# A change to a kernel

A Trainium2 kernel in raw Bass. Each change is traced through the code before it is run; then its result is given, and at the end why.

## The inputs

From the reference program:

~~~python
kernel_name = 'mk_xattn_ffn_d2_seqx_r8_9e25c6'
~~~

The reference program's inputs, by name, type and shape:

~~~text
x: float32 [4, 256, 128]
ctx_768: float32 [4, 256, 96]
L0_xattn_Wq: float32 [128, 128]
L0_xattn_bq: float32 [128]
L0_xattn_Wk: float32 [96, 128]
L0_xattn_bk: float32 [128]
L0_xattn_Wv: float32 [96, 128]
L0_xattn_bv: float32 [128]
L0_ffn_gate_w: float32 [64, 128]
L0_ffn_gate_b: float32 [64]
L0_ffn_w1: float32 [64, 88, 128]
L0_ffn_w2: float32 [64, 128, 88]
L0_ffn_w3: float32 [64, 88, 128]
L0_ffn_ws1: float32 [176, 128]
L0_ffn_ws2: float32 [128, 176]
L0_ffn_ws3: float32 [176, 128]
L1_xattn_Wq: float32 [128, 128]
L1_xattn_bq: float32 [128]
L1_xattn_Wk: float32 [128, 96]
L1_xattn_bk: float32 [128]
L1_xattn_Wv: float32 [128, 96]
L1_xattn_bv: float32 [128]
L1_xattn_Wo: float32 [128, 128]
L1_xattn_bo: float32 [128]
L1_ffn_Wr: float32 [128, 8]
L1_ffn_W1: float32 [8, 128, 512]
L1_ffn_b1: float32 [8, 512]
L1_ffn_W2: float32 [8, 512, 128]
L1_ffn_b2: float32 [8, 128]
~~~

## The kernel

This version passes the check below. Parts that the changes do not touch are left out, as marked.

~~~python
from contextlib import ExitStack
import concourse.bass as bass
from concourse import mybir
F32 = mybir.dt.float32
F32R = mybir.dt.float32r
BF16 = mybir.dt.bfloat16
F16 = mybir.dt.float16
I32 = mybir.dt.int32
U32 = mybir.dt.uint32
ALU = mybir.AluOpType
ACT = mybir.ActivationFunctionType
X = mybir.AxisListType.X
P = 128
T = 1024
NC = T // P
NB = 4
TB = T // NB
# ... lines 18 to 21 left out
SI = 2 * I0
GE = 8
# ... lines 24 to 26 left out
NH, HD = 16, 8
PARTS_Q = (0, 1, 2, 0, 1, 2, 0, 1)
PARTS_K = (0, 0, 0, 1, 1, 1, 2, 2)
# ... lines 30 to 35 left out
RING0 = 3
WCOLS = GE * (SI + P)
# ... lines 38 to 48 left out
ROUTER_BANK, ROUTER_BANK_T, SUM_BANK = (1, 7), (0, 7), (7, 1, 2)
LAST_CHUNKS = ((0, 4), (4, 2), (6, 2))
TILE0 = NB * NH
def rows_at(q):
# ... lines 53 to 59 stand in the diff
    return P * NF if QS[q][1] is not None else ROWS1
SCALE1 = 1.0 / float(HD) ** 0.5
E1, F1 = 8, 512
RING1 = 3
CAP1 = int(T * 1.25 / E1)
NF = F1 // P
SPARSE = (3, 4, 5, 6)
# ... lines 67 to 73 stand in the diff
QS = DENSE_FIRST + [(e, None) for e in SPARSE] + DENSE_LAST
NQ, Q0 = len(QS), len(DENSE_FIRST)
ND = E1 - NS
NT = NQ * NF
SLOTS = LAG + 64 + NT + 2
A_WQ0, A_WQ1, A_WO1, A_GATE, A_WS1, A_WS3, A_WR, A_END = 0, 128, 256, 384, 448, 624, 800, 808
B_BQ0, B_BQ1, B_B1, B_B2, B_END = 0, 1, 2, 34, 42
def view(ap, *dims):
    return bass.AP(ap.tensor, ap.offset, [list(ap.ap[0])] + [list(d) for d in dims])
def build(nc, x_in, ctx_in, packa_in, packc_in, bias_in, gateb_in, bo_in, ws2_in, w13_in, w2_in,
          ew1_in, ew2_in, out):
    with ExitStack() as ctx:
        def sb(name, shape, dt=F32):
            return ctx.enter_context(nc.sbuf_tensor(name, shape, dt))
        def sem(name):
            return ctx.enter_context(nc.semaphore(name))
        def sems(name, n):
            return [sem(f"{name}{i}") for i in range(n)]
# ... lines 92 to 96 left out
        iota_i = sb("iota_i", [P, E0], I32)
# ... lines 98 to 101 left out
        selw = sb("selw", [3 * E1, E1, P], BF16)
        x = sb("x", [P, NC, P])
        ctxT = sb("ctxT", [P, T])
# ... lines 105 to 114 left out
        xn = sb("xn", [P, NC, XW])
        xnT = sb("xnT", [P, T])
        big = sb("big", [P, NH * T // 2])
        pbuf = sb("pbuf", [P, 2, NC * GS], BF16)
        work = pbuf[:, :, :].rearrange("p a n -> p (a n)").bitcast(F32)
        qkbuf, vbuf = sb("qkbuf", [P, 2, T]), sb("vbuf", [P, NC, P])
        qbuf, kbuf = qkbuf[:, 0, :], qkbuf[:, 1, :]
        frbuf = sb("frbuf", [P, 5120], F32R)
        splits = sb("splits", [P, RING1 * 4 * F1], F32R)
        ew = sb("ew", [P, RING1, 2, F1])
# ... lines 125 to 145 left out
        def w13(e):
            at = (e // GE) % RING0 * WCOLS + (e % GE) * SI
            return big[:, at:at + SI]
        def w2(e):
            at = (e // GE) % RING0 * WCOLS + GE * SI + (e % GE) * P
            return big[0:I0, at:at + P]
        parts = sb("parts", [P, 3, T], BF16)
        xb = ctxT[:, :].rearrange("p (a s) -> p a s", a=2)
        PTs = splits[:, 0:4 * T].rearrange("p (j t) -> p j t", j=4)
        wslot = sb("wslot", [P, 3, NPAIR])
        slot_token = sb("slot_token", [P, 3, NPAIR], U32)
        token_f = sb("token_f", [P, NPAIR])
        token_i = sb("token_i", [P, NC, 2], I32)
# ... lines 159 to 166 left out
        ks = sb("ks", [P, NH, T], BF16)
# ... lines 168 to 175 left out
        xTh, xTl = frbuf[:, 0:T], frbuf[:, T:2 * T]
        SPLIT = 4 * F1
        def expert_split(e, i):
            at = e % RING1 * SPLIT + i * F1
            return splits[:, at:at + F1]
        XS = NS * 3 * XW
        xs = big[:, 0:XS].rearrange("p (r a w) -> p r a w", r=NS, a=3)
        xsT = sb("xsT", [P, 2, ROWS1], F32R)
        ysT = big[:, XS:XS + 2 * ROWS1].rearrange("p (r s) -> p r s", r=2)
        yrow = ctxT[:, 0:6 * P].rearrange("p (r a d) -> p r a d", r=2, a=3)
        ysum = ks[:, 0:4, :].rearrange("p h t -> p (h t)").bitcast(F32).rearrange(
            "p (k c d) -> p k c d", k=2, c=NC)
        zrow = vbuf[:, 0:2, :].rearrange("p c d -> p (c d)")[:, 0:XW]
        act = work[:, 0:4 * 512].rearrange("p (r n) -> p r n", r=4)
        NA = 3
        acth = frbuf[:, 2 * T:2 * T + NA * 512].rearrange("p (r n) -> p r n", r=NA)
        actl = frbuf[:, 2 * T + NA * 512:2 * T + 2 * NA * 512].rearrange("p (r n) -> p r n", r=NA)
# ... lines 193 to 195 left out
        rp, rtop, ridxf, wtok, wres = (
            sres[:, :, :].rearrange("p c e -> p (c e)")[:, i * NC * E1:(i + 1) * NC * E1]
            .rearrange("p (c e) -> p c e", c=NC) for i in range(5))
        ridx = sb("ridx", [P, NC, 8], U32)
        roh = sb("roh", [P, NC, 2, E1], BF16)
        rkeep = sres[:, :, :].rearrange("p c e -> p (c e)")[:, 5 * NC * E1:7 * NC * E1].rearrange(
            "p (c k e) -> p c k e", c=NC, k=2)
        rtv, rsum = sb("rtv", [P, NC, 2]), sb("rsum", [P, NC])
        row_i, didx = sb("row_i", [P, 2, NC], I32), sb("didx", [P, NC, 2], U32)
        soff_i, soff = sb("soff_i", [P, 2, NS], I32), sb("soff", [P, 2, NS])
        splace = sres[:, :, :].rearrange("p c e -> p (c e)")[:, 7 * NC * E1:7 * NC * E1 + 8 * NS].rearrange(
            "p (c k e) -> p c k e", c=4, k=2)
        ssum = sres[:, :, :].rearrange("p c e -> p (c e)")[:, 7 * NC * E1 + 8 * NS:7 * NC * E1 + 8 * NS + 8
                                                         ].rearrange("p (c k) -> p c k", c=4)
        wparts = sb("wparts", [P, NC, 3, E1], BF16)
        wT = biased[0:3 * E1, :, :].rearrange("p c e -> p (c e)")[:, 0:T // 2].bitcast(BF16)
        disp_dram = nc.dram_tensor("dispatched", [NS * ROWS1, XW], F32, kind="Internal").ap()
        y_dram = nc.dram_tensor("returned", [2 * T, P], F32, kind="Internal").ap()
        xn_dram = nc.dram_tensor("normalised", [T, P], F32, kind="Internal").ap()
        kscratch = nc.dram_tensor("k_parts", [NCOMB, P, T], BF16, kind="Internal").ap()
        qscratch = nc.dram_tensor("q_parts", [NB, 3, P, TB], BF16, kind="Internal").ap()
        ld_x, ld_ctx, ld_wq0, ld_packa, ld_packc, ld_small = (
            sem("ld_x"), sem("ld_ctx"), sem("ld_wq0"), sem("ld_packa"), sem("ld_packc"),
            sem("ld_small"))
        ld_w0, ld_w1 = sems("ld_w0_", RING0), sems("ld_w1_", RING1)
        c_row, c_all = sem("c_row"), sem("c_all")
        dve_step, pool_step = sem("dve_step"), sem("pool_step")
        ln_var, ln_rstd, ln_out, ln_tps, ln_tsb = (
            sem("ln_var"), sem("ln_rstd"), sem("ln_out"), sem("ln_tps"), sem("ln_tsb"))
        k0_ps, k0_sb, v0_ps, v0_sb = sem("k0_ps"), sem("k0_sb"), sem("v0_ps"), sem("v0_sb")
        k1_ps, k1_hi, k1_res, k1_mid, k1_lo = (
            sem("k1_ps"), sem("k1_hi"), sem("k1_res"), sem("k1_mid"), sem("k1_lo"))
        v1_ps, v1_sb, kd_out, ks_in = sem("v1_ps"), sem("v1_sb"), sem("kd_out"), sem("ks_in")
        q0_ps, q0_sb, s0_ps, m0_sb, p0_sb = (
            sem("q0_ps"), sem("q0_sb"), sem("s0_ps"), sem("m0_sb"), sem("p0_sb"))
        t0_ps, t0_sb, o0_ps, x1_sb = sem("t0_ps"), sem("t0_sb"), sem("o0_ps"), sem("x1_sb")
        g_ps, g_sub, g_exp, g_score, g_sel, g_rank, g_parts = (
            sem("g_ps"), sem("g_sub"), sem("g_exp"), sem("g_score"), sem("g_sel"), sem("g_rank"),
            sem("g_parts"))
        sh_ps, sh_sil, sh_sb, sh_out = sem("sh_ps"), sem("sh_sil"), sem("sh_sb"), sem("sh_out")
        e_P, e_W, e_id, e_xb, e_xgT, e_T, e_PTa, e_PTv = (
            sem("e_P"), sem("e_W"), sem("e_id"), sem("e_xb"), sem("e_xgT"), sem("e_T"), sem("e_PTa"), sem("e_PTv"))
        xn_out, e_xg = sem("xn_out"), sems("e_xg", 2)
        e_H, e_sil, e_gv, e_gTp, e_gT = (
            sem("e_H"), sem("e_sil"), sem("e_gv"), sem("e_gTp"), sem("e_gT"))
        e_Y, e_yh, e_yl, e_comb = sem("e_Y"), sem("e_yh"), sem("e_yl"), sem("e_comb")
        z_sb, z_T, x2_sb = sem("z_sb"), sem("z_T"), sem("x2_sb")
        q1_ps, q1_f, q1_hi, q1_res, q1_mid, q1_lo = (
            sem("q1_ps"), sem("q1_f"), sem("q1_hi"), sem("q1_res"), sem("q1_mid"), sem("q1_lo"))
        qd_out, qs_in, nm_in = sem("qd_out"), sems("qs_in", NB), sems("nm_in", 2 * NB)
        a_zero, a_S, a_max, a_nmp, a_nmTp, a_nmT, a_ST, a_exp = (
            sem("a_zero"), sem("a_S"), sem("a_max"), sem("a_nmp"), sem("a_nmTp"), sem("a_nmT"),
            sem("a_ST"), sem("a_exp"))
        a_O, a_oun, a_oT, a_on, a_onTp, a_onT, a_out, x3_sb = (
            sem("a_O"), sem("a_oun"), sem("a_oT"), sem("a_on"), sem("a_onTp"), sem("a_onT"),
            sem("a_out"), sem("x3_sb"))
        r_x, r_ps, r_sub, r_exp, r_oh, r_rank, r_wp, r_wTp, r_wT = (
            sem("r_x"), sem("r_ps"), sem("r_sub"), sem("r_exp"), sem("r_oh"), sem("r_rank"),
            sem("r_wp"), sem("r_wTp"), sem("r_wT"))
# ... lines 255 to 265 stand in the diff
        def chunk(c):
            return slice(c * P, (c + 1) * P)
        def batch(b):
            return slice(b * TB, (b + 1) * TB)
        LN_CHUNKS = ([range(0, 4), range(4, 8)] * 2 + [range(2 * b, 2 * b + 2) for b in range(NB)]
# ... lines 271 to 280 left out
        def tail_chunk(step, e):
            for c in range(NC):
                if TAIL_LAST[c][step] == e if c in TAIL_LAST else (
                        NH * (c // 2) + TAIL_AT[step] + TAIL_STEP * (c % 2) == e):
                    return c
# ... lines 286 to 291 stand in the diff
                at = g % RING0 * WCOLS
                es = slice(g * GE, (g + 1) * GE)
                sp.dma_start(big[:, at:at + GE * SI].rearrange("p (e i) -> p e i", e=GE),
                             w13_in[:, es, :]).then_inc(ld_w0[g % RING0], 16)
                sp.dma_start(big[0:I0, at + GE * SI:at + WCOLS].rearrange("p (e d) -> p e d", e=GE),
                             w2_in[:, es, :]).then_inc(ld_w0[g % RING0], 16)
            def expert_weights(e):
                sp.dma_start(ew[:, e % RING1, 0, :], ew1_in[:, e, :]).then_inc(ld_w1[e % RING1], 16)
                sp.dma_start(ew[:, e % RING1, 1, :].rearrange("p (f d) -> p f d", f=NF),
                             ew2_in[:, e, :, :]).then_inc(ld_w1[e % RING1], 16)
# ... lines 302 to 308 left out
            for g in range(RING0):
                group_weights(g)
            for part, done in enumerate((k1_hi, k1_mid, k1_lo)):
                sp.wait_ge(done, 2)
                at, n = PARTS_K.index(part), PARTS_K.count(part)
                sp.dma_start(kscratch[at:at + n].rearrange("i p t -> p i t"),
                             view(parts[:, part, :], (0, n), (1, T))).then_inc(kd_out, 16)
            for h2 in range(2):
                sp.wait_ge(ln_out, 3 + h2)
                sp.dma_start(xn_dram.rearrange("(c p) d -> p c d", p=P)[:, 4 * h2:4 * h2 + 4, :],
                             xn[:, 4 * h2:4 * h2 + 4, 0:P]).then_inc(xn_out, 16)
            sp.wait_ge(kd_out, 48)
            sp.wait_ge(xn_out, 32)
            stacked = kscratch.rearrange("i (d h) t -> (i d) h t", d=HD)
# ... lines 323 to 336 stand in the diff
                    sp.wait_ge(e_xgT, NG)
                expert_weights(e)
            def queries_stacked(b):
                sp.wait_ge(q1_hi, b + 1)
# ... lines 341 to 346 left out
                rows = qscratch[b].rearrange("j (d h) t -> (j d) h t", d=HD)
                for i in range(0, NCOMB, 3):
                    n = min(3, NCOMB - i)
                    sp.dma_start(qs[i * HD:(i + n) * HD, b, :, :], rows[0:n * HD]
# ... lines 351 to 358 left out
            queries_stacked(0)
            queries_stacked(1)
            sp.wait_ge(c_all, 1 + NB)
            for k in range(2 * NB):
# ... lines 363 to 387 stand in the diff
            sp.wait_ge(st_out, 16 * len(LAST_CHUNKS))
        @block.gpsimd
        def _(pool):
            steps = [0]
            def chained(ins):
                steps[0] += 1
                ins.then_inc(pool_step, 1)
                pool.wait_ge(pool_step, steps[0])
# ... lines 396 to 411 left out
            pool.tensor_scalar(iota_s[:, :], iota_e[:, :], 1.0, None, ALU.add).then_inc(c_all, 1)
# ... lines 413 to 422 left out
            pool.wait_ge(ln_rstd, 2)
            pool.iota(token_i[:, :, 0], pattern=[[P, NC]], base=0, channel_multiplier=0)
            chained(pool.iota(token_i[:, :, 1], pattern=[[0, NC]], base=0, channel_multiplier=1))
# ... lines 426 to 433 stand in the diff
            for part in range(3):
                chained(pool.affine_select(
                    out=selw[:, :, :], in_=selw[:, :, :], compare_op=ALU.not_equal, fill=1.0,
                    base=-E1 * part, pattern=[[-1, E1], [0, P]], channel_multiplier=1))
# ... lines 438 to 445 left out
            for h2 in range(2):
# ... lines 447 to 450 left out
                                           in1=sparts[:, cs, :, 0], op=ALU.subtract))
                chained(pool.tensor_copy(sparts[:, cs, :, 1], sres[:, cs, :]))
                pool.tensor_tensor(out=sparts[:, cs, :, 2], in0=sres[:, cs, :],
# ... lines 454 to 461 stand in the diff
                if g >= 2:
                    pool.wait_ge(e_xgT, g - 1)
                for j in range(NPAIR):
                    pool.indirect_dma_start(
                        out=xg[:, g % 2, j, :], out_offset=None, in_=xn_dram,
                        in_offset=bass.IndirectOffsetOnAxis(
                            ap=slot_token[:, g % 3, j:j + 1], axis=0)).then_inc(e_xg[g % 2], 16)
            ones_pair = 0x3F803F80
            chained(pool.memset(ks[KROWS:KROWS + 3, :, :].bitcast(I32), ones_pair))
# ... lines 471 to 483 left out
            pool.tensor_tensor(out=x[:, :, :], in0=x[:, :, :], in1=view(bo[:, :], (0, NC), (1, P)),
                               op=ALU.add).then_inc(x2_sb, 1)
# ... lines 486 to 495 left out
            def split_weights(e, i):
                high, low, split = expert_split(e, 2 * i), expert_split(e, 2 * i + 1), (f_w1, f_w2)[i]
                pool.wait_ge(ld_w1[e % RING1], 32 * (e // RING1 + 1))
                if e >= RING1:
                    pool.wait_ge((f_H, f_Y)[i], NF * (1 + max(
                        q for q in range(NQ) if QS[q][0] == e - RING1)))
                chained(pool.tensor_copy(high, ew[:, e % RING1, i, :]))
                pool.tensor_tensor(out=low, in0=ew[:, e % RING1, i, :], in1=high.bitcast(F32),
                                   op=ALU.subtract).then_inc(split, 1)
            def dispatch_rows(h2):
# ... lines 506 to 531 stand in the diff
                maxima_parts(k)
                if k < 2 * RING1:
                    split_weights(k // 2, k % 2)
            power(8)
            dispatch_rows(0)
# ... lines 537 to 555 stand in the diff
            a.dma_start(packc[:, :, :], packc_in).then_inc(ld_packc, 16)
            for h2 in range(2):
                a.wait_ge(k0_ps, h2 + 1)
                a.copy(k0T[:, half(h2)], bank[h2][:, :]).then_inc(k0_sb, 1)
# ... lines 560 to 572 left out
            def norm_transposed(step):
                a.wait_ge(ln_tps, step + 1)
                at, n = LN_CHUNKS[step][0] * P, len(LN_CHUNKS[step]) * P
                a.copy(xnT[:, at:at + n], bank[LN_BANK[step]][:, 0:n]).then_inc(ln_tsb, 1)
# ... lines 577 to 669 left out
            for i in (5, 6):
                a.copy(bank[i][:, :], view(zero[:, :], (0, 512))).then_inc(a_zero, 1)
            for s in range(SLOTS):
# ... lines 673 to 678 left out
                for h2 in range(2):
# ... lines 680 to 685 left out
                    if e == ROUTER_WT[h2]:
                        a.wait_ge(r_wTp, h2 + 1)
                        a.copy(wT[:, half(h2)], bank[ROUTER_BANK_T[h2]][0:3 * E1, :].bitcast(
# ... lines 689 to 702 left out
                if c is not None:
# ... lines 704 to 706 left out
                if not 0 <= n < NT:
                    continue
                q, f = n // NF, n % NF
                expert, w = QS[q][0], width(q)
# ... lines 711 to 715 left out
                    a.wait_ge(f_Y, n - NA + 1)
                a.activation(acth[:, n % NA, 0:w], bank[n % 3][:, 0:w], ACT.Gelu,
                             bias=bias).then_inc(f_hi, 1)
                if n >= 4:
# ... lines 720 to 725 stand in the diff
                return pe.matmul(out_, lhsT, rhs, start=start, stop=stop, skip_group_check=True)
            pe.wait_ge(ld_ctx, 16)
            pe.wait_ge(ld_packc, 16)
            pe.wait_ge(c_row, 1)
# ... lines 730 to 741 left out
            def norm_transposes(step):
# ... lines 743 to 747 left out
                for i, c in enumerate(LN_CHUNKS[step]):
                    ins = pe.transpose(bank[LN_BANK[step]][:, chunk(i)], xn[:, c, 0:P], ident[:, :])
# ... lines 750 to 820 left out
            def two_batches(tokens, i):
                return view(tokens[:, batch(i)], (2 * TB, 2), (1, TB))
# ... lines 823 to 845 left out
            def combine(g, b=None):
                pe.wait_ge(e_PTa, 2 * (g + 1))
                pe.wait_ge(e_PTv, 2 * (g + 1))
                for i in range(2) if b is None else [b % 2]:
                    for y, ready in ((yh, e_yh), (yl, e_yl)):
                        pe.wait_ge(ready, g + 1)
                        for j in range(NPAIR):
                            if b is None:
# ... lines 854 to 857 left out
                            ins = mm(out_, y[:, j, :], slots, start=False,
                                     stop=(g == NG - 1 and j == NPAIR - 1 and y is yl))
# ... lines 860 to 870 left out
            def hidden(g):
                pe.wait_ge(e_xb, g + 1)
                pe.wait_ge(ld_w0[g % RING0], 32 * (g // RING0 + 1))
# ... lines 874 to 1011 left out
            def output_transposes(c):
# ... lines 1013 to 1018 left out
                for g4 in range(4):
                    at = g4 * TB + i * P
                    ins = pe.transpose(bank[4][:, chunk(g4)], oun[:, at:at + P], ident[:, :])
                ins.then_inc(a_oT, 1)
            def normed_transposes(c):
                pe.wait_ge(a_on, c + 1)
                if 1 <= c < NC - 1:
                    pe.wait_ge(x3_sb, c)
# ... lines 1027 to 1033 left out
            def router_logits(h2):
# ... lines 1035 to 1037 left out
                for c in range(4 * h2, 4 * h2 + 4):
                    ins = mm(bank[ROUTER_BANK[h2]][:, c * E1:(c + 1) * E1], xnT[:, chunk(c)],
                             packa[:, A_WR:A_WR + E1])
                ins.then_inc(r_ps, 1)
            def router_ranks(h2):
                pe.wait_ge(r_oh, h2 + 1)
                for c in range(4 * h2, 4 * h2 + 4):
                    o = bank[ROUTER_BANK[h2]][:, c * 2 * E1:(c + 1) * 2 * E1]
# ... lines 1046 to 1051 left out
            def router_transposes(h2):
                pe.wait_ge(r_wp, h2 + 1)
                for c in range(4 * h2, 4 * h2 + 4):
                    ins = pe.transpose(
                        bank[ROUTER_BANK_T[h2]][0:3 * E1, :].bitcast(BF16)[:, chunk(c)],
                        wparts[:, c, :, :].rearrange("p k e -> p (k e)"), identb[:, :])
                ins.then_inc(r_wTp, 1)
            def ffn_hidden(n):
                q, f = n // NF, n % NF
                e, h2 = QS[q]
                if f == 0:
                    pe.wait_ge(f_w1, e + 1)
                    if h2 is None:
                        pe.wait_ge(xs_sb, q - Q0 + 1)
# ... lines 1066 to 1074 left out
                if h2 is None:
                    xh, xl = xsT[:, 0, :], xsT[:, 1, :]
                else:
                    xh, xl = xTh[:, half(h2)], xTl[:, half(h2)]
                o = bank[n % 3][:, 0:width(q)]
                mm(o, wh, xh, stop=False)
                mm(o, wh, xl, start=False, stop=False)
                mm(o, wl, xh, start=False).then_inc(f_H, 1)
            def ffn_out(n):
                q, f = n // NF, n % NF
                e, w = QS[q][0], width(q)
                if n == 0:
                    pe.wait_ge(a_exp, NB * NH)
                if n == NF:
                    pe.wait_ge(x3_sb, NC)
                if f == 0 and q >= 2:
                    pe.wait_ge(f_yw, q - 1)
                if f == 0:
                    pe.wait_ge(f_w2, e + 1)
# ... lines 1094 to 1100 left out
            def weight_rows(q):
                e, h2 = QS[q]
# ... lines 1103 to 1105 left out
                    pe.wait_ge(a_oun, 2 * NB)
                else:
                    pe.wait_ge(f_wbc, dq - 1)
                if q >= Q0:
# ... lines 1110 to 1116 stand in the diff
                    pe.wait_ge(xs_sb, j)
                for a, n in enumerate((P, P, REST1)):
                    ins = pe.transpose(bank[7][:, a * P:a * P + n], xs[0:n, j, a, 0:P],
                                       ident[0:n, 0:n])
                ins.then_inc(xs_ps, 1)
            def returned_transposes(j):
                pe.wait_ge(f_yw, Q0 + j + 1)
                pe.wait_ge(f_wbc, 2 * S0)
                if j >= 2:
                    pe.wait_ge(y_sc, j - 1)
                for a, n in enumerate((P, P, REST1)):
                    ins = pe.transpose(bank[5 + j % 2][0:n, chunk(a)],
                                       ysT[:, j % 2, a * P:a * P + n], ident[:, :])
                ins.then_inc(y_ps, 1)
            def sum_transposes(i):
                first, n = LAST_CHUNKS[i]
                pe.wait_ge(f_acc, 2 * (ND - 1) - 1 + i)
                if i == 0:
                    pe.wait_ge(xs_sb, NS)
# ... lines 1136 to 1141 left out
            for s in range(SLOTS):
# ... lines 1143 to 1150 left out
                if 0 <= n < NT:
                    ffn_hidden(n)
                for name in ("normed transposes", "output", "transposes"):
                    c = tail_chunk(name, e)
                    if c is not None:
                        tail_steps[name](c)
                for h2 in range(2):
                    for at, step in ((NORM_T, norm_transposes), (ROUTER_LOGITS, router_logits),
                                     (ROUTER_RANKS, router_ranks),
                                     (ROUTER_T, router_transposes)):
                        if e == at[h2]:
                            step(8 + h2 if step is norm_transposes else h2)
# ... lines 1163 to 1166 left out
                for q in range(NQ):
                    if n == rows_at(q) and QS[q][1] is not None:
                        weight_rows(q)
                for j in range(NS):
                    if n == sparse_at(j, XT_AT):
                        dispatched_transposes(j)
                if 2 <= n < NT + 2:
                    ffn_out(n - 2)
                for j in range(NS):
                    if n == sparse_at(j, YT_AT):
                        returned_transposes(j)
            for i in range(len(LAST_CHUNKS)):
                sum_transposes(i)
        @block.vector
        def _(v):
            steps = [0]
            def chained(ins):
                steps[0] += 1
                ins.then_inc(dve_step, 1)
                v.wait_ge(dve_step, steps[0])
            def statistics(step):
# ... lines 1188 to 1194 left out
                v.tensor_scalar(veps[:, cs[0]:cs[-1] + 1], mv[:, cs[0]:cs[-1] + 1, 1], EPS, None,
                                ALU.add).then_inc(ln_var, 1)
            def normalise(step):
# ... lines 1198 to 1200 left out
                for c in LN_CHUNKS[step]:
                    ins = v.tensor_scalar(xn[:, c, 0:P], x[:, c, :], mv[:, c, 0:1], rstd[:, c:c + 1],
                                          ALU.subtract, ALU.mult)
# ... lines 1204 to 1219 left out
            for h2 in range(2):
                v.wait_ge(q0_ps, h2 + 1)
                v.tensor_scalar(q0T[:, half(h2)], bank[2 + h2][:, :], biases[:, B_BQ0:B_BQ0 + 1],
                                float(P) ** -0.5, ALU.add, ALU.mult).then_inc(q0_sb, 1)
# ... lines 1224 to 1227 left out
            def residual1(c):
# ... lines 1229 to 1231 left out
                v.scalar_tensor_tensor(out=x[:, c, :], in0=bank[c % 2][:, 0:P],
                                       scalar=rs0[:, c:c + 1], in1=x[:, c, :], op0=ALU.mult,
                                       op1=ALU.add).then_inc(x1_sb, 1)
# ... lines 1235 to 1251 left out
            def gate_less_maximum(h2):
# ... lines 1253 to 1257 left out
                v.tensor_tensor(out=gate_tmp(ra, h2), in0=logits,
                                in1=view(nmg[:, cs], (1, 4), (0, E0)), op=ALU.add
# ... lines 1260 to 1287 left out
            def shared_product(i):
                v.wait_ge(sh_sil, i + 1)
                v.tensor_tensor(out=hs[i // 2][:, half(i % 2)], in0=bank[SH_BANKS[i][1]][0:I0, :],
                                in1=shared_silu(i), op=ALU.mult).then_inc(sh_sb, 1)
# ... lines 1292 to 1308 left out
            def dispatch(g, chunks=range(NC)):
# ... lines 1310 to 1314 left out
                v.tensor_tensor(out=view(onehots[g % RINGH][:, c * GS:c * GS + 1], (CAP0, n * GE),
                                         (2, CAP0 // 2), (1, 2)),
                                in0=view(rk[:, g, c, 0, 0:1], (2, n * GE), (0, CAP0 // 2), (1, 2)),
                                in1=view(iota_s[:, 0:1], (0, n * GE), (2, CAP0 // 2), (1, 2)),
# ... lines 1319 to 1321 left out
            def slot_values(g):
                v.wait_ge(e_W, g + 1)
                for s in range(2):
                    ps = slice(64 * s, 64 * s + 64)
                    v.reduce_sum(wslot[ps, g % 3, :],
                                 view(bank[2][ps, NW * s:NW * s + 1], (2 * NW, NPAIR), (1, 3)), X)
                    ins = v.reduce_sum(
                        token_f[ps, :],
                        view(bank[2][ps, NW * s + 3:NW * s + 4], (2 * NW, NPAIR), (1, 2)), X)
# ... lines 1331 to 1347 left out
            for g in range(NG):
# ... lines 1349 to 1352 left out
                for j in range(NPAIR):
                    at = (j % 2) * SI + I0
                    ins = v.scalar_tensor_tensor(out=gv[:, j, :], in0=bank[5 + j // 2][:, at:at + I0],
                                                 scalar=wslot[:, g % 3, j:j + 1], in1=sil[:, j, :],
                                                 op0=ALU.mult, op1=ALU.mult)
# ... lines 1358 to 1370 left out
            def residual2(b):
                v.wait_ge(z_T, b + 1)
                xb2 = x[:, 2 * b:2 * b + 2, :]
                v.tensor_tensor(out=xb2, in0=xb2,
                                in1=bank[Z_BANK[b]][:, 0:TB].rearrange(
                                    "p (c d) -> p c d", c=2), op=ALU.add).then_inc(x2_sb, 1)
# ... lines 1377 to 1379 left out
            def queries(b):
                v.wait_ge(q1_ps, b + 1)
                v.tensor_scalar(qf[:, batch(b)], bank[6 + b % 2][:, 0:TB],
                                biases[:, B_BQ1:B_BQ1 + 1], SCALE1, ALU.add,
                                ALU.mult).then_inc(q1_f, 1)
# ... lines 1385 to 1416 left out
            def router_less_maximum(h2):
                cs = slice(4 * h2, 4 * h2 + 4)
                logits = bank[ROUTER_BANK[h2]][:, h2 * 4 * E1:(h2 + 1) * 4 * E1].rearrange(
# ... lines 1420 to 1422 left out
                v.tensor_tensor(out=rp[:, cs, :], in0=logits, in1=view(rsum[:, cs], (1, 4), (0, E1)),
                                op=ALU.add).then_inc(r_sub, 1)
            def router_choices(h2):
# ... lines 1426 to 1435 left out
                v.tensor_tensor(out=roh[:, cs, :, :],
                                in0=view(iota_e[:, :], (0, 4), (0, 2), (1, E1)),
                                in1=view(ridxf[:, first, 0:1], (8, 4), (1, 2), (0, E1)),
                                op=ALU.is_equal).then_inc(r_oh, 1)
                v.wait_ge(r_oh, h2 + 1)
                chained(v.tensor_tensor(out=rsum[:, cs], in0=rtop[:, cs, 0], in1=rtop[:, cs, 1],
                                        op=ALU.add))
                chained(v.reciprocal(rsum[:, cs], rsum[:, cs]))
                chained(v.tensor_tensor(out=rtv[:, cs, :], in0=rtop[:, cs, 0:2],
                                        in1=view(rsum[:, cs], (1, 4), (0, 2)), op=ALU.mult))
            def router_weights(h2):
                cs, first, n = slice(4 * h2, 4 * h2 + 4), 4 * h2, 4 * 2 * E1
                v.wait_ge(r_rank, h2 + 1)
                chained(v.scalar_tensor_tensor(
                    out=rkeep[:, cs, :, :].rearrange("p c k e -> p (c k e)"),
                    in0=bank[ROUTER_BANK[h2]][:, h2 * n:(h2 + 1) * n], scalar=float(CAP1),
                    in1=roh[:, cs, :, :].rearrange("p c k e -> p (c k e)"),
                    op0=ALU.is_le, op1=ALU.mult))
                chained(v.tensor_tensor(
                    out=splace, in0=bank[ROUTER_BANK[h2]][:, h2 * n:(h2 + 1) * n].rearrange(
                        "p (c k e) -> p c k e", c=4, k=2)[:, :, :, S0:S0 + NS],
                    in1=view(soff[:, 0, 0:1], (0, 4), (NS, 2), (1, NS)), op=ALU.add))
                chained(v.tensor_tensor(out=splace, in0=splace, in1=rkeep[:, cs, :, S0:S0 + NS],
                                        op=ALU.mult))
# ... lines 1460 to 1466 stand in the diff
                chained(v.tensor_tensor(out=wtok[:, cs, :], in0=rkeep[:, cs, 0, :],
                                        in1=rkeep[:, cs, 1, :], op=ALU.add))
                chained(v.tensor_copy(wparts[:, cs, 0, :], wtok[:, cs, :]))
# ... lines 1470 to 1475 left out
            def weighted(q, at=0, n=512):
                e, h2 = QS[q]
                dq = dense_count(q)
                acc = accT[:, h2 * 512 + at:h2 * 512 + at + n]
                v.wait_ge(f_Y, NF * (q + 1))
                v.wait_ge(f_wbc, dq + 1)
                v.scalar_tensor_tensor(out=acc if e == 0 else ywt[:, h2, at:at + n],
                                       in0=bank[3 + q % 2][:, at:at + n],
                                       scalar=biases[:, B_B2 + e:B_B2 + e + 1],
                                       in1=wbc[:, dq % 2, at:at + n], op0=ALU.add,
                                       op1=ALU.mult).then_inc(f_yw, 1)
            def dispatched_operands(j):
                v.wait_ge(xs_ps, j + 1)
                if j >= 1:
                    v.wait_ge(f_H, NF * (Q0 + j))
                chained(v.tensor_copy(xsT[:, 0, :], bank[7][:, 0:ROWS1]))
                v.tensor_tensor(out=xsT[:, 1, :], in0=bank[7][:, 0:ROWS1],
                                in1=xsT[:, 0, :].bitcast(F32), op=ALU.subtract
                                ).then_inc(xs_sb, 1)
            def returned(j):
                q = Q0 + j
                v.wait_ge(f_Y, NF * (q + 1))
                if j >= 2:
                    v.wait_ge(y_ps, j - 1)
                v.tensor_scalar(ysT[:, j % 2, :], bank[3 + q % 2][:, 0:ROWS1],
# ... lines 1501 to 1512 stand in the diff
                acc = accT[:, h2 * 512 + at:h2 * 512 + at + n]
                if e >= 1:
                    v.wait_ge(f_yw, q + 1 + at // n)
# ... lines 1516 to 1518 left out
                    v.tensor_tensor(out=acc, in0=acc, in1=ywt[:, h2, at:at + n],
                                    op=ALU.add).then_inc(f_acc, 1)
            for s in range(SLOTS):
# ... lines 1522 to 1532 left out
                if c is not None:
                    v.wait_ge(a_oT, c + 1)
                    if c == 0:
                        v.wait_ge(z_out, 32)
                    chained(v.reciprocal(rden[:, c, :], view(bank[4][:, HD:HD + 1], (32, NH))))
                    v.tensor_tensor(out=onrm[:, c, :].rearrange("p (h d) -> p h d", h=NH),
                                    in0=view(bank[4][:, 0:1], (32, NH), (1, HD)),
                                    in1=view(rden[:, c, :], (1, NH), (0, HD)),
                                    op=ALU.mult).then_inc(a_on, 1)
                c = tail_chunk("residual", e)
                if c is not None:
# ... lines 1544 to 1546 left out
                    v.tensor_tensor(out=x[:, c, :], in0=x[:, c, :],
                                    in1=bank[NORMED_BANK[c]][:, 0:P],
                                    op=ALU.add).then_inc(x3_sb, 1)
                for h2 in range(2):
                    if e == STATISTICS[h2]:
                        v.wait_ge(x3_sb, 4 * h2 + 4)
# ... lines 1553 to 1559 left out
                    if e == ROUTER_CHOICES[h2]:
                        router_choices(h2)
                    if e == ROUTER_WEIGHTS[h2]:
                        router_weights(h2)
# ... lines 1564 to 1569 stand in the diff
                    v.wait_ge(f_Y, n - NA + 1)
                w = width(n // NF)
                v.tensor_tensor(out=actl[:, n % NA, 0:w], in0=act[:, n % 4, 0:w],
# ... lines 1573 to 1585 stand in the diff
                        dispatched_operands(j)
                    if n == sparse_at(j, YS_AT):
                        returned_weighted(j)
                for q in range(NQ):
                    if n == rows_at(q) and QS[q][1] is not None:
# ... lines 1591 to 1610 stand in the diff
    from concourse.bass_utils import run_bass_kernel_spmd
    a = {k: np.asarray(v) for k, v in inputs.items()}
    cat = np.concatenate
    def by_feature(w):
        return w.reshape(-1, NH, HD).transpose(0, 2, 1).reshape(-1, P)
    arrays = {
        "x": a["x"].reshape(NC, P, P).transpose(1, 0, 2),
        "ctxT": a["ctx_768"].reshape(T, CD).T,
        "packa": cat([a["L0_xattn_Wq"], by_feature(a["L1_xattn_Wq"].T), a["L1_xattn_Wo"].T,
                      a["L0_ffn_gate_w"].T, a["L0_ffn_ws1"].T, a["L0_ffn_ws3"].T,
                      a["L1_ffn_Wr"]], axis=1),
        "packc": np.pad(cat([cat([a["L0_xattn_Wk"], a["L0_xattn_bk"][None]], 0)[:, None],
                      cat([a["L0_xattn_Wv"], a["L0_xattn_bv"][None]], 0)[:, None],
                      by_feature(cat([a["L1_xattn_Wk"].T, a["L1_xattn_bk"][None]], 0))[:, None],
                      cat([a["L1_xattn_Wv"].T, a["L1_xattn_bv"][None]], 0)[:, None]], axis=1),
                        ((0, P - CD - 1), (0, 0), (0, 0))),
        "biases": cat([a["L0_xattn_bq"][:, None], by_feature(a["L1_xattn_bq"]).T,
                       a["L1_ffn_b1"].reshape(E1, NF, P).transpose(2, 0, 1).reshape(P, E1 * NF),
                       a["L1_ffn_b2"].T], axis=1),
        "gateb": a["L0_ffn_gate_b"][None],
        "bo": a["L1_xattn_bo"][None],
        "ws2": a["L0_ffn_ws2"].T.reshape(2, I0, P).transpose(1, 0, 2),
        "w13": cat([a["L0_ffn_w1"], a["L0_ffn_w3"]], axis=1).transpose(2, 0, 1),
        "w2": a["L0_ffn_w2"].transpose(2, 0, 1),
        "ew1": a["L1_ffn_W1"].transpose(1, 0, 2),
        "ew2": a["L1_ffn_W2"].reshape(E1, NF, P, P).transpose(2, 0, 1, 3),
# ... lines 1637 to 1645 left out
~~~

## The check

Each version is built for the chip and then run in the instruction-level simulator with its race detector on. The run must end, and the outputs must be finite and agree with the reference within bounds. A version can fail by a data race, a semaphore race, a deadlock, NaN or inf, wrong values, a read of memory that it has not written, or a refusal by the build. The simulator fills memory that was never written with NaN and refuses most reads of bytes that still belong to an earlier tile.

## Change 1, to the kernel above

~~~diff
--- before.py
+++ after.py
@@ -53,7 +53,7 @@
     return min(NF * q + 5, NT - 2)
 def dense_count(q):
     return q if q < Q0 else q - NS
-XT_AT, YT_AT, YS_AT = -2, 7, 7
+XT_AT, Y_AT, YT_AT, YS_AT = -2, 5, 6, 6
 def sparse_at(j, step):
     return NF * (Q0 + j) + step
 def width(q):
@@ -67,7 +67,7 @@
 S0, NS = SPARSE[0], len(SPARSE)
 ROWS1 = 2 * CAP1
 REST1 = ROWS1 - 2 * P
-XW = P + 2
+XW = P + 4
 OOB = 4 * T
 DENSE_FIRST = [(e, h2) for h2 in range(2) for e in range(S0)]
 DENSE_LAST = [(e, h2) for e in range(S0 + NS, E1) for h2 in range(2)]
@@ -255,11 +255,10 @@
         f_w1, f_w2, f_H, f_act, f_hi, f_lo, f_Y, f_bc, f_wbc, f_yw, f_acc = (
             sem("f_w1"), sem("f_w2"), sem("f_H"), sem("f_act"), sem("f_hi"), sem("f_lo"), sem("f_Y"),
             sem("f_bc"), sem("f_wbc"), sem("f_yw"), sem("f_acc"))
-        z_row, z_out, r_slot, d_first, d_second = (
-            sem("z_row"), sem("z_out"), sem("r_slot"), sems("d_first", 4), sem("d_second"))
-        xs_in, xs_ps, xs_sb = sems("xs_in", NS), sem("xs_ps"), sem("xs_sb")
+        z_row, z_out, r_slot, d_rows = sem("z_row"), sem("z_out"), sem("r_slot"), sem("d_rows")
+        xs_in, xs_k, xs_ps, xs_sb = sems("xs_in", NS), sem("xs_k"), sem("xs_ps"), sem("xs_sb")
         y_ps, y_sc, y_out, ys_in, x4_y = (
-            sem("y_ps"), sem("y_sc"), sems("y_out", 2), sem("ys_in"), sem("x4_y"))
+            sem("y_ps"), sem("y_sc"), sems("y_out", 2), sems("ys_in", 2), sem("x4_y"))
         f_oT, x4_sb, st_out = sem("f_oT"), sem("x4_sb"), sem("st_out")
         def half(h2):
             return slice(h2 * 512, h2 * 512 + 512)
@@ -286,6 +285,13 @@
             return None
         VALUES1_AT = (3, 5)
         block = ctx.enter_context(nc.Block())
+        def returned_rows(queue, h2):
+            for j in range(2):
+                queue.wait_ge(y_out[j], 48 * NS // 2)
+            for k in range(2):
+                at = k * T + h2 * T // 2
+                queue.dma_start(ysum[:, k, 4 * h2:4 * h2 + 4, :], y_dram[at:at + T // 2].rearrange(
+                    "(c p) d -> p c d", p=P)).then_inc(ys_in[h2], 16)
         @block.sync
         def _(sp):
             def group_weights(g):
@@ -323,14 +329,15 @@
             for at in range(0, NH, KHEADS):
                 sp.dma_start(ks[0:KROWS, at:at + KHEADS, :], stacked[:, at:at + KHEADS, :],
                              max_dma_last_dim=2 * T).then_inc(ks_in, 16)
-            sp.wait_ge(z_row, 2)
-            sp.dma_start(disp_dram.rearrange("(p r) w -> p r w", p=P),
-                         view(zrow, (0, NS * ROWS1 // P), (1, XW))).then_inc(z_out, 16)
-            sp.dma_start(y_dram.rearrange("(p r) d -> p r d", p=P),
-                         view(zrow, (0, 2 * T // P), (1, P))).then_inc(z_out, 16)
             for g in range(RING0, NG):
                 sp.wait_ge(e_Y, g - RING0 + 1)
                 group_weights(g)
+                if g == RING0:
+                    sp.wait_ge(z_row, 2)
+                    sp.dma_start(disp_dram.rearrange("(p r) w -> p r w", p=P),
+                                 view(zrow, (0, NS * ROWS1 // P), (1, XW))).then_inc(z_out, 16)
+                    sp.dma_start(y_dram.rearrange("(p r) d -> p r d", p=P),
+                                 view(zrow, (0, 2 * T // P), (1, P))).then_inc(z_out, 16)
             sp.wait_ge(e_T, NPAIR * (NG - 1))
             for e in range(RING1):
                 if e == 2:
@@ -363,25 +370,22 @@
                 maxima_stacked(k)
                 if k < 2:
                     queries_stacked(2 + k)
-            for e in range(RING1, E1):
+            def dispatched_rows(j):
+                rows = disp_dram[j * ROWS1:(j + 1) * ROWS1].rearrange("(k r) w -> r k w", k=2)
+                sp.dma_start(xs[:, j, 0:2, :], rows[0:P]).then_inc(xs_in[j], 16)
+                for k in range(2):
+                    sp.dma_start(xs[k * REST1 // 2:(k + 1) * REST1 // 2, j, 2, :],
+                                 rows[P:CAP1, k]).then_inc(xs_in[j], 16)
+            for e in range(RING1, 2 * RING1):
                 sp.wait_ge(f_w2, e - RING1 + 1)
                 expert_weights(e)
-            def dispatched_rows(j):
-                at = j * ROWS1
-                sp.dma_start(xs[:, j, 0:2, :], disp_dram[at:at + 2 * P].rearrange(
-                    "(a p) w -> p a w", p=P)).then_inc(xs_in[j], 16)
-                sp.dma_start(xs[0:REST1, j, 2, :], disp_dram[at + 2 * P:at + ROWS1]
-                             ).then_inc(xs_in[j], 16)
-            for c in range(4):
-                sp.wait_ge(d_first[c], 32)
-            sp.wait_ge(d_second, 16 * NC)
+            sp.wait_ge(d_rows, 16 * 2 * NC)
             for j in range(NS):
                 dispatched_rows(j)
-            for j in range(2):
-                sp.wait_ge(y_out[j], 48 * NS // 2)
-            for k in range(2):
-                sp.dma_start(ysum[:, k, :, :], y_dram[k * T:(k + 1) * T].rearrange(
-                    "(c p) d -> p c d", p=P)).then_inc(ys_in, 16)
+            for e in range(2 * RING1, E1):
+                sp.wait_ge(f_w2, e - RING1 + 1)
+                expert_weights(e)
+            returned_rows(sp, 0)
             for i, (c, n) in enumerate(LAST_CHUNKS):
                 sp.wait_ge(x4_sb, i + 1)
                 sp.dma_start(out[:, c:c + n, :], x[:, c:c + n, :]).then_inc(st_out, 16)
@@ -426,8 +430,8 @@
             chained(pool.tensor_copy(sparts[:, :, :, 3:5],
                                      view(token_i[:, 0, 0:1], (2, NC), (0, E0), (1, 2))))
             chained(pool.iota(row_i[:, :, :], pattern=[[T, 2], [P, NC]], base=0, channel_multiplier=1))
-            pool.tensor_copy(xn[:, :, P + 1:P + 2].bitcast(I32),
-                             view(row_i[:, 0, 0:1], (1, NC), (1, 1)))
+            pool.tensor_copy(xn[:, :, P + 2:XW].bitcast(I32),
+                             view(row_i[:, 0, 0:1], (1, NC), (NC, 2)))
             chained(pool.iota(soff_i[:, :, :], pattern=[[CAP1, 2], [ROWS1, NS]], base=-1 - OOB,
                               channel_multiplier=0))
             chained(pool.tensor_copy(soff[:, :, :], soff_i[:, :, :]))
@@ -454,8 +458,8 @@
                                    in1=sparts[:, cs, :, 1], op=ALU.subtract).then_inc(g_parts, 1)
             pool.wait_ge(g_parts, 2)
             pool.wait_ge(x1_sb, NC)
-            pool.memset(zrow[:, 0:P + 1], 0.0).then_inc(z_row, 1)
-            pool.memset(zrow[:, P + 1:XW].bitcast(I32), OOB).then_inc(z_row, 1)
+            pool.memset(zrow[:, 0:P + 2], 0.0).then_inc(z_row, 1)
+            pool.memset(zrow[:, P + 2:XW].bitcast(I32), OOB).then_inc(z_row, 1)
             pool.wait_ge(xn_out, 32)
             for g in range(NG):
                 pool.wait_ge(e_id, g + 1)
@@ -506,26 +510,26 @@
                 pool.wait_ge(r_slot, 2 * h2 + 2)
                 pool.wait_ge(z_out, 32)
                 for c in range(4 * h2, 4 * h2 + 4):
-                    pool.indirect_dma_start(
-                        out=disp_dram, in_=xn[:, c, :], in_offset=None,
-                        out_offset=bass.IndirectOffsetOnAxis(ap=didx[:, c, 0:1], axis=0),
-                        bounds_check=NS * ROWS1 - 1, oob_is_err=False).then_inc(d_first[c % 4], 16)
-                for c in range(4 * h2, 4 * h2 + 4):
-                    pool.wait_ge(d_first[c % 4], 16 * (c // 4 + 1))
-                    pool.tensor_copy(xn[:, c, P:P + 1], rtv[:, c, 1:2])
-                    chained(pool.tensor_copy(xn[:, c, P + 1:P + 2].bitcast(I32),
-                                             row_i[:, 1, c:c + 1]))
-                    pool.indirect_dma_start(
-                        out=disp_dram, in_=xn[:, c, :], in_offset=None,
-                        out_offset=bass.IndirectOffsetOnAxis(ap=didx[:, c, 1:2], axis=0),
-                        bounds_check=NS * ROWS1 - 1, oob_is_err=False).then_inc(d_second, 16)
+                    for k in range(2):
+                        pool.indirect_dma_start(
+                            out=disp_dram, in_=xn[:, c, :], in_offset=None,
+                            out_offset=bass.IndirectOffsetOnAxis(ap=didx[:, c, k:k + 1], axis=0),
+                            bounds_check=NS * ROWS1 - 1, oob_is_err=False).then_inc(d_rows, 16)
+            def second_choices(j):
+                pool.wait_ge(xs_in[j], 48)
+                n = REST1 // 2
+                pool.tensor_copy(view(xs[n:2 * n, j, 2, P:P + 1].bitcast(I32), (2, 2)),
+                                 view(xs[n:2 * n, j, 2, P + 1:P + 2].bitcast(I32), (2, 2))
+                                 ).then_inc(xs_k, 1)
             def return_rows(j):
+                pool.wait_ge(xs_k, j + 1)
                 pool.wait_ge(y_sc, j + 1)
                 for a, n in enumerate((P, P, REST1)):
+                    at = P + 2 + a % 2
                     pool.indirect_dma_start(
                         out=y_dram, in_=yrow[0:n, j % 2, a, :], in_offset=None,
                         out_offset=bass.IndirectOffsetOnAxis(
-                            ap=xs[0:n, j, a, P + 1:XW].bitcast(U32), axis=0),
+                            ap=xs[0:n, j, a, at:at + 1].bitcast(U32), axis=0),
                         bounds_check=2 * T - 1, oob_is_err=False).then_inc(y_out[j % 2], 16)
             pool.wait_ge(e_comb, NG - 1 + NB)
             for k in range(2 * NB):
@@ -537,19 +541,21 @@
             power(9)
             dispatch_rows(1)
             for e in range(RING1, E1):
+                if e == 2 * RING1:
+                    for j in range(NS):
+                        second_choices(j)
                 for i in range(2):
                     split_weights(e, i)
                 if e >= 2 * RING1:
                     return_rows(e - 2 * RING1)
             for j in range(E1 - 2 * RING1, NS):
                 return_rows(j)
-            for h2 in range(2):
-                xh = x[:, 4 * h2:4 * h2 + 4, :]
-                pool.wait_ge(ys_in, 32)
-                chained(pool.tensor_tensor(out=xh, in0=xh, in1=ysum[:, 0, 4 * h2:4 * h2 + 4, :],
-                                           op=ALU.add))
-                pool.tensor_tensor(out=xh, in0=xh, in1=ysum[:, 1, 4 * h2:4 * h2 + 4, :],
-                                   op=ALU.add).then_inc(x4_y, 1)
+            pool.wait_ge(x3_sb, NC)
+            pool.wait_ge(ys_in[1], 32)
+            chained(pool.tensor_tensor(out=x[:, 4:8, :], in0=x[:, 4:8, :], in1=ysum[:, 0, 4:8, :],
+                                       op=ALU.add))
+            pool.tensor_tensor(out=x[:, 4:8, :], in0=x[:, 4:8, :], in1=ysum[:, 1, 4:8, :],
+                               op=ALU.add).then_inc(x4_y, 1)
         @block.scalar
         def _(a):
             a.dma_start(ctxT[0:CD, :], ctx_in).then_inc(ld_ctx, 16)
@@ -720,6 +726,7 @@
                     a.wait_ge(f_lo, n - 3)
                 a.activation(act[:, n % 4, 0:w], bank[n % 3][:, 0:w], ACT.Gelu,
                              bias=bias).then_inc(f_act, 1)
+            returned_rows(a, 1)
         @block.tensor
         def _(pe):
             def mm(out_, lhsT, rhs, start=True, stop=True):
@@ -1110,7 +1117,7 @@
                     pe.wait_ge(y_sc, NS)
                 mm(bank[5 + dq % 2][:, :], selw[:, e, :], wT[:, half(h2)]).then_inc(f_bc, 1)
             def dispatched_transposes(j):
-                pe.wait_ge(xs_in[j], 32)
+                pe.wait_ge(xs_in[j], 48)
                 if j == 0:
                     pe.wait_ge(r_wT, 2)
                 else:
@@ -1460,7 +1467,7 @@
                 chained(v.reduce_sum(ssum, splace, X))
                 v.tensor_scalar(didx[:, cs, :], ssum, float(OOB), None, ALU.add
                                 ).then_inc(r_slot, 1)
-                v.tensor_copy(xn[:, cs, P:P + 1], rtv[:, cs, 0:1]).then_inc(r_slot, 1)
+                v.tensor_copy(xn[:, cs, P:P + 2], rtv[:, cs, 0:2]).then_inc(r_slot, 1)
                 chained(v.tensor_tensor(out=rkeep[:, cs, :, :], in0=rkeep[:, cs, :, :],
                                         in1=view(rtv[:, first, 0:1], (2, 4), (1, 2), (0, E1)),
                                         op=ALU.mult))
@@ -1501,12 +1508,13 @@
                                 biases[:, B_B2 + QS[q][0]:B_B2 + QS[q][0] + 1], None, ALU.add
                                 ).then_inc(f_yw, 1)
             def returned_weighted(j):
+                v.wait_ge(xs_k, j + 1)
                 v.wait_ge(y_ps, j + 1)
                 if j >= 2:
                     v.wait_ge(y_out[j % 2], 48 * (j // 2))
                 for a, n in enumerate((P, P, REST1)):
                     ins = v.tensor_scalar(yrow[0:n, j % 2, a, :], bank[5 + j % 2][0:n, chunk(a)],
-                                          xs[0:n, j, a, P:P + 1], None, ALU.mult)
+                                          xs[0:n, j, a, P + a % 2:P + a % 2 + 1], None, ALU.mult)
                 ins.then_inc(y_sc, 1)
             def summed(q, at=0, n=512):
                 e, h2 = QS[q]
@@ -1564,6 +1572,9 @@
                 n = e - TILE0 - 1
                 if not 0 <= n < NT:
                     continue
+                for j in range(NS):
+                    if n == sparse_at(j, Y_AT):
+                        returned(j)
                 v.wait_ge(f_act, n + 1)
                 v.wait_ge(f_hi, n + 1)
                 if n >= NA:
@@ -1573,13 +1584,11 @@
                                 in1=acth[:, n % NA, 0:w].bitcast(F32), op=ALU.subtract
                                 ).then_inc(f_lo, 1)
                 for q in range(NQ - 1):
-                    sparse = QS[q][1] is None
+                    if QS[q][1] is None:
+                        continue
                     if n == min(rows_at(q) + 1, NT - 1):
-                        if sparse:
-                            returned(q - Q0)
-                        else:
-                            weighted(q)
-                    if n == min(rows_at(q) + 2, NT - 1) and not sparse:
+                        weighted(q)
+                    if n == min(rows_at(q) + 2, NT - 1):
                         summed(q)
                 for j in range(NS):
                     if n == sparse_at(j, XT_AT):
@@ -1591,20 +1600,26 @@
                         dq = dense_count(q)
                         v.wait_ge(f_bc, dq + 1)
                         v.tensor_copy(wbc[:, dq % 2, :], bank[5 + dq % 2][:, :]).then_inc(f_wbc, 1)
+            def returned_sum():
+                xh = x[:, 0:4, :]
+                v.wait_ge(ys_in[0], 32)
+                chained(v.tensor_tensor(out=xh, in0=xh, in1=ysum[:, 0, 0:4, :], op=ALU.add))
+                chained(v.tensor_tensor(out=xh, in0=xh, in1=ysum[:, 1, 0:4, :], op=ALU.add))
             def layer_sum(i):
                 c, n = LAST_CHUNKS[i]
                 v.wait_ge(f_oT, i + 1)
-                v.wait_ge(x4_y, (c + n - 1) // 4 + 1)
+                if i == 1:
+                    v.wait_ge(x4_y, 1)
                 v.tensor_tensor(out=x[:, c:c + n, :], in0=x[:, c:c + n, :],
                                 in1=bank[SUM_BANK[i]][:, 0:n * P].rearrange(
                                     "p (c d) -> p c d", c=n), op=ALU.add).then_inc(x4_sb, 1)
             for at in (0, TB):
                 weighted(NQ - 1, at, TB)
-            layer_sum(0)
             for at in (0, TB):
                 summed(NQ - 1, at, TB)
-            layer_sum(1)
-            layer_sum(2)
+            returned_sum()
+            for i in range(len(LAST_CHUNKS)):
+                layer_sum(i)
 def kernel(**inputs):
     import numpy as np
     import concourse.bacc as bacc
~~~

### Trace

1. Hunks in order.
- Constants: new `Y_AT` = 5; `YT_AT`, `YS_AT` go from 7 to 6; `XW` = 132.
- Semaphores: `d_rows` replaces `d_first`/`d_second`; new `xs_k`; `ys_in` becomes two.
- `returned_rows`: waits `y_out`, loads half of `ysum`.
- SP: the zero-fill moves into the group loop. `dispatched_rows` becomes three DMAs behind one wait on `d_rows`. Experts 6 and 7 load afterwards.
- Pool: `xn` index columns 130:132, `zrow` memsets, scatters, `second_choices`, `return_rows`, sum of x chunks 4:8.
- ACT: `returned_rows(a, 1)`. PE: `xs_in` wait of 48.
- DVE: two weights into `xn`, `xs_k` wait, `returned` moved, `returned_sum`, tail reordered.

2. Constants. CAP1 = 160, ROWS1 = 320, REST1 = 64, NF = 4, S0 = 3, NS = 4, Q0 = 6, NQ = 12, NT = 48. `sparse_at(j, s)` = 24 + 4j + s. `zrow` takes 132 of 256 columns. `XS` = 1584, and `ysT` ends at 2224 of the 8192 columns of `big`. `xn` grows by 64 bytes.

3. Do the indices land correctly? `row_i[p, k, c]` = kT + 128c + p. The view `(1, NC), (NC, 2)` reads element c + 8k, so columns 130 and 131 hold the return rows of choices 0 and 1. The shape is [128, 8, 2] on both sides. The memsets give columns 128 and 129 the value 0 and columns 130 and 131 the value OOB = 4096, which exceeds the bound 2047.

4. Do slots match rows? `soff[k, j]` = 160k + 320j − 1 − OOB, so choice k occupies rows 320j + 160k + rank − 1. `"(k r) w -> r k w"` gives `rows[r, k]`.
- Block a = 0 holds choice 0, ranks 1..128; a = 1 holds choice 1.
- Block 2 takes `rows[128:160, k]` into partitions 0:32 (k = 0) and 32:64 (k = 1).
- `a % 2` picks columns 128/130 for a = 0 and 2, and 129/131 for a = 1.
- `second_choices` copies columns 129, 131 to 128, 130 on partitions 32:64, which fixes the choice-1 half of block 2. Start partition 32, SBUF, I32 on both sides: legal on Pool.
- PE transposes read only `0:P`, which this copy leaves alone.

5. Dispatch counts. 2 halves × 4 chunks × 2 × 16 = 256 = `16 * 2 * NC`, the full total, so partial completions cannot meet it. The scatters wait `r_slot` 2·h2 + 2, which covers `didx` and columns 128:130. Columns 130:132 come from a Pool copy followed by `chained` Pool steps. `xs_in[j]` reaches 48, and both waiters ask for 48. `xs_k` is incremented only by Pool compute in j order, and both readers wait j + 1.

6. Can the moved zero-fill race or hang? It follows `sp.wait_ge(e_Y, 1)` and `z_row` ≥ 2. Pool's memsets precede its gather loop, so no cycle forms. `z_out` ≥ 32 is still awaited in `dispatch_rows` and on DVE at c == 0. NG is left out; `g == RING0` needs NG > 3, and the loop bound `range(RING0, NG)` is unchanged.

7. SP/Pool cycle? SP loads e = 3, 4, 5 after `f_w2` 1, 2, 3, given at k = 1, 3, 5, then waits `d_rows`. Pool dispatches, splits 3..5, and runs `second_choices` 0..3 on `xs_in`. Split 6 needs `ld_w1[0]` ≥ 96; SP issues it after `f_w2` ≥ 4, given by split(3, 1). That split waits `f_Y` ≥ 16 (dense tiles q ≤ 3), and split(5, 1) waits `f_Y` ≥ 24, reached at PE slot 25. DVE first needs `xs_k` at slot 30. PE up to slot 25 needs DVE's `dispatched_operands(0)` at slot 22, which DVE passes before slot 30. Split(6, 0) waits `f_H` 28 and split(6, 1) `f_Y` 28; `return_rows(0)` then waits `y_sc` 1. Split 7 follows, needed at n = 40. The chain is acyclic.

8. The earlier schedule, j = 0 (q = 6, tiles 24..27). PE slot 29 runs `ffn_out(27)`, giving `f_Y` = 28; it needs DVE's `f_lo` for tile 27, from DVE slot 27. `returned(0)` at the start of DVE slot 29 waits `f_Y` ≥ 28. PE slot 30 runs `returned_transposes(0)`, waiting `f_yw` ≥ 7. DVE slot 30 runs `returned_weighted(0)`. For j = 3: slots 41, 42, 42.
`f_yw` order: `weighted(5)` at 20 + 5 + 1 = 26, `returned` at 29, 33, 37, 41, `weighted(10)` at min(45, 46) + 1 = 46. The counts are 6, 7..10, 11, in q order. `ffn_out` for q = 8 (n = 32, slot 34) waits `f_yw` ≥ 7, guarding bank 3.

9. Banks 5 and 6. `returned_transposes` keeps `f_wbc` ≥ 6 and `y_sc` ≥ j − 1. `weight_rows(10)` at PE slot 45 waits `y_sc` ≥ 4, given at DVE slot 42. `returned(j)` waits `y_ps` ≥ j − 1: j = 2 at slot 37 needs PE slot 30. `returned_weighted(2)` at slot 38 waits `y_out[0]` ≥ 48, from `return_rows(0)`; `returned_weighted(3)` needs `return_rows(1)`, after split(7, 1), which waits `f_Y` ≥ 32. Both are met upstream.

10. Return loads. `y_out[j]` totals 2 × 48 = 96 = `48 * NS // 2`. ACT issues its pair after its last activation; nothing upstream needs ACT later. Destinations are chunks 0:4 and 4:8, disjoint, with 32 on each `ys_in`. `at` = kT + 512·h2 matches. `ysum` overlays `ks`, last read by attention; the `y_out` waits follow `f_Y` of sparse tiles, which follow PE's `x3_sb` ≥ 8 wait at n == 4.

11. Does x race? Pool adds to chunks 4:8 after `x3_sb` ≥ 8 and `ys_in[1]`; its two adds are chained. DVE's normalise reads of x precede `r_slot`, on which Pool waited. `layer_sum(1)` waits `x4_y` ≥ 1; `layer_sum(2)` follows it on the DVE queue, behind the same wait, on chunks 6:8. `returned_sum` chains both adds, so `layer_sum(0)` reads finished data. Its first read follows `x3_sb` waits on DVE.

12. Tail. `f_acc`: summed q = 0..5 with e ≥ 1 gives 4, q = 10 gives 5, and the last two give 6 and 7. `sum_transposes(i)` waits 5 + i, all supplied before `layer_sum(0)`. With `layer_sum(0)` later, `sum_transposes(1)` may overlap it, in banks 1 and 7, which differ. The removed block took `d_first`, `d_second` and the in-place `xn` rewrites with it, and no remaining access relied on them. SP now issues the `xs` loads before experts 6 and 7; the last users of `big` precede `d_rows` through the router chain, whose lines are left out.

13. Weighing. No certain fault was found; counts, indices and banks agree. The riskiest new access is the Pool rewrite of `xs[32:64, j, 2]`, read by the scatter offsets and the DVE scalar. It is closed by `pool.wait_ge(xs_in[j], 48)` before it and the two `xs_k` waits after it. Residual risk lies in omitted lines and the strided I32 copies. The version is expected to pass.

Verdict before the run: it passes the check (chance of passing: 77 in 100).

### Result

The version failed with a data race.

~~~text
RaceCondition: Serialization hazard (Pool instruction with Q7 core 2 reading SBUF partitions 32-47 then Pool instruction with Q7 core 0 reading SBUF partitions 32-47): the earlier instruction is Pool instruction #161 and engine Pool is only synchronized with Pool instructions through #160 when the current instruction issues; two Q7 cores both reading, or both writing, the same 16 SBUF partitions at the same time can corrupt data and hang the Pool engine (seen on trn2 hardware). Make the Pool engine wait for the earlier instruction's completion before it issues the current one.
Earlier instruction:
I-613 :  PL TensorTensor wait:S[pool_step]>=56 out=[dt.float32r@splits_set+5632:[[6144, 128], [1, 512]]] in=[dt.float32@ew_set+2560:[[3072, 128], [1, 512]], dt.float32@splits_set+5120:[[6144, 128], [1, 512]]] op=AluOpType.subtract  update:S[f_w2]++1
Current instruction:
I-615 :  PL TensorCopy wait:S[xs_in0]>=48 out=[dt.int32@big_set+262536:[[8192, 32], [2, 2]]] in=[dt.int32@big_set+262537:[[8192, 32], [2, 2]]]  update:S[xs_k]++1
~~~

## Trying a fix

The message names Pool #161, the `subtract` of `split_weights(5, 1)`, which completes with `f_w2` at 6. It starts at partition 0, so core 2 reads 32-47. The next Pool compute instruction is `second_choices(0)`. Its operand starts at partition `n` = REST1 // 2 = 32, and cores count from there, so core 0 reads 32-47. Its only wait, `xs_in[0]` at 48, says nothing of #161. Step 4 checked that the start was legal, not this overlap. The added call at `e == 2 * RING1` set the fault off. The same slip follows: `split_weights(6, 0)` starts at partition 0 with no wait on the last copy. The repair tried here supplies completion waits on both sides. `f_w2` and `xs_k` already count exactly these instructions, so no new semaphore is needed.

~~~diff
--- before.py
+++ after.py
@@ -522,4 +522,5 @@
                                  view(xs[n:2 * n, j, 2, P + 1:P + 2].bitcast(I32), (2, 2))
                                  ).then_inc(xs_k, 1)
+                pool.wait_ge(xs_k, j + 1)
             def return_rows(j):
                 pool.wait_ge(xs_k, j + 1)
@@ -543,4 +544,5 @@
             for e in range(RING1, E1):
                 if e == 2 * RING1:
+                    pool.wait_ge(f_w2, 2 * RING1)
                     for j in range(NS):
                         second_choices(j)
~~~

At `e == 6` exactly six splits have raised `f_w2`, so the first wait covers #161 and cannot hang. Each copy then completes before the next copy or `split_weights(6, 0)` issues. Both waits are on increments that Pool has already issued, so no cycle between engines is added. The remaining risk is a second fault that this one hid, in the new return loads, in the tail sums or in left-out lines. Chance of passing: 77 in 100.

The patched version passed the check.

The run confirms that the build and the check accept the two waits; the patched version was not run on a chip. The fault is cured, since the added waits order completion on both sides of the copies. The second hunk was not tested alone. The first hunk's waits between the four copies are more than the overlap needs: all start at partition 32, so one `pool.wait_ge(xs_k, NS)` after the loop would serve. What is given up is the overlap of the copies with each other and with the neighbouring splits.

## Why change 1 failed

The hazard needs no shared tensor: two Q7 cores may not both read, or both write, the same 16 partitions at once. The rule comes from the message, and the Trainium skill's "GPSIMD Engine Reference" says that consecutive Pool instructions are no barrier between cores. Before the change, the printed successors of the unchained subtract were DMAs and full-width compute instructions, so there each core kept its partitions. On a chip, whether the two cores meet depends on timing.

The trace in hindsight. Step 4 stopped too early at "Start partition 32, SBUF, I32 on both sides: legal on Pool." The operands are legal, but it left out which cores serve those partitions. Step 7 had the order "splits 3..5, and runs `second_choices` 0..3" but looked only for deadlock. Step 13 picked the right access and called it "closed by `pool.wait_ge(xs_in[j], 48)`", but that wait orders the copy against DMAs, not against the preceding Pool instruction.

The printed code showed both facts: the subtract in `split_weights` is not `chained`, and `second_choices` is Pool compute on partitions 32:64 with no `pool_step` or `f_w2` wait. This called for a check of both neighbours.

To carry over. When a change puts two GpSimd compute instructions with different start partitions next to each other, work out which cores serve each. If different cores read, or different cores write, the same 16 partitions, Pool must wait for the earlier instruction to complete before it issues the later one, even when they touch different tensors. Check both neighbours of an added instruction. A wait on a DMA semaphore does not by itself give that order.
